# A change to a kernel

A Trainium2 kernel in raw Bass. Each change is traced through the code before it is run; then its result is given, and at the end why.

## The inputs

From the reference program:

~~~python
kernel_name = 'mk_adaln_d1_jaxref_r2_8c51b6'
~~~

The reference program's inputs, by name, type and shape:

~~~text
L0_attn_x: float32 [1, 8192, 512]
L0_attn_A: float32 [512, 16, 16]
L0_attn_Bm: float32 [512, 16]
L0_attn_Cm: float32 [512, 16]
L0_attn_Dm: float32 [512]
L0_attn_ln_w: float32 [512]
L0_attn_ln_b: float32 [512]
L0_attn_W_out: float32 [512, 512]
L0_attn_b_out: float32 [512]
L0_ffn_Win: float32 [512, 64]
L0_ffn_bin_: float32 [64]
L0_ffn_W1: float32 [64, 16]
L0_ffn_b1: float32 [64, 16]
L0_ffn_W2: float32 [64, 16]
L0_ffn_b2: float32 [64]
L0_ffn_Wout: float32 [64, 512]
L0_ffn_bout: float32 [512]
L0_c: float32 [1, 512]
L0_wmod: float32 [512, 3072]
~~~

## The kernel

This version passes the check below. Parts that the changes do not touch are left out, as marked.

~~~python
import numpy as np
import concourse.bass as bass
from concourse import mybir
from contextlib import ExitStack
P = 128
D = 512
T = 8192
NS = 16
L = P
# ... lines 10 to 26 stand in the diff
EPS = 1e-5
TPS = 4
NT = NC // TPS
TPU = 2
NU = NC // TPU
UW = TPU * P
XS = 8
FP = 2
LAG = 4
RELU_RING = 4
# ... lines 37 to 43 stand in the diff
                     Win_in, bin_in, W1_in, b1_in, W2_in, b2_in, Wout_in, bout_in, c_in, wmod_in, out):
    f32 = mybir.dt.float32
    bf16 = mybir.dt.bfloat16
    ALU = mybir.AluOpType
    ACT = mybir.ActivationFunctionType
    AX = mybir.AxisListType
    kscr = nc.dram_tensor("kernel_taps", [D, 2 * L], f32, kind="Internal").ap()
# ... lines 51 to 53 left out
    with ctx:
        def sb(name, shape, dt=f32):
            return ctx.enter_context(nc.sbuf_tensor(name, shape, dt))
        def sem(name):
# ... lines 58 to 69 stand in the diff
        mask8 = sb("mask8", [P, GC])
        par = sb("par", [P, 2])
        ST = sb("ST", [P, 3, NC])
        ccol = sb("ccol", [P, QB])
        DmT = sb("DmT", [P, QB])
        cbsb = sb("cbsb", [P, 2 * QB])
        lnwb = sb("lnwb", [P, 2 * QB])
        bs6 = sb("bs6", [P, 4, 6])
        half_neg = sb("half_neg", [P, 8])
# ... lines 79 to 106 stand in the diff
        part = C0[:, 1024:1280].bitcast(bf16)
        WoutN = C0[:, 1280:1792]
        WoutS = GB
        WinS = sb("WinS", [P, QB, M])
# ... lines 111 to 121 left out
        PS = ctx.enter_context(nc.psum_tensor("PS", [P, 8, 512], f32))
        def pv_ps(r):
            return PS[:, 2 * r:2 * r + 2, :].rearrange("p b (s w) -> p (b s) w", w=128)
        def w_ps(r):
            return PS[:, 4 + r, :].rearrange("p (g w) -> p g w", w=64)
        S = {}
# ... lines 128 to 136 left out
        ld_wm = [sem(f"ld_wm{j}") for j in range(6)]
        x_ld = [sem(f"x_ld{r}") for r in range(XR)]
        t_ld = [sem(f"t_ld{r}") for r in range(3)]
        xc_ld = [sem(f"xc_ld{r}") for r in range(XS)]
# ... lines 141 to 148 stand in the diff
            with nc.allow_non_contiguous_dma(reason="columns of a few hundred elements"):
                sp.dma_start(ccol[:, :], c_in[0].rearrange("(k p) -> p k", p=P)).then_inc(S["ld_c"], 16)
                sp.dma_start(bcn[0:64, :], Bm_in.rearrange("(g c) n -> g (c n)", c=GC)).then_inc(S["ld_bc"], 16)
                sp.dma_start(bcn[64:128, :], Cm_in.rearrange("(g c) n -> g (c n)", c=GC)).then_inc(S["ld_bc"], 16)
                wv = wmod_in.rearrange("(k p) n -> p k n", p=P)
                for i in range(2):
# ... lines 155 to 163 stand in the diff
                sp.dma_start(lnwb[:, QB:], lnb_in.rearrange("(k p) -> p k", p=P)).then_inc(S["ld_small"], 16)
            def load_x(c):
                if c >= XR:
                    sp.wait_ge(S["xh_r"], c - XR + 1)
                sp.dma_start(xst[:, c % XR, :], x_t[:, c, :]).then_inc(x_ld[c % XR], 16)
# ... lines 169 to 175 stand in the diff
                    sp.dma_start(b2row, bout_in.partition_broadcast(P)).then_inc(S["ld_w"], 16)
                    for r in range(2):
                        sp.dma_start(WoutN[64 * r:64 * r + 64, :], Wout_in).then_inc(S["ld_w"], 16)
                        for dst, src in ((W1c, W1_in), (b1c, b1_in), (W2c, W2_in)):
# ... lines 180 to 219 stand in the diff
                sp.wait_ge(S["x3_r"], TPU * (u + 1))
                sp.dma_start(out_t[:, u * TPU:(u + 1) * TPU, :], xr[b]).then_inc(x_st[b], 16)
                if u + XS < NU:
                    sp.wait_ge(x_st[b], 16 * (u // XS + 1))
# ... lines 224 to 227 left out
        def _(gp):
            nch = [0]
            def chain(ins):
                nch[0] += 1
                ins.then_inc(S["pchain"], 1)
                gp.wait_ge(S["pchain"], nch[0])
# ... lines 234 to 244 left out
            def rstd_of(var, mean, rstd, nmr, w, done):
                chain(gp.tensor_scalar(rstd, var, EPS, 0.0, ALU.add, ALU.add))
                chain(gp.tensor_tensor(rstd, rstd, half_neg[:, 0:w], ALU.pow))
                chain(gp.tensor_tensor(nmr, mean, rstd, ALU.mult))
                gp.tensor_scalar(nmr, nmr, -1.0, 0.0, ALU.mult, ALU.add).then_inc(done, 1)
            def scale_x(c):
                gp.wait_ge(S["xh_r"], c + 1)
# ... lines 252 to 289 stand in the diff
                    gp.wait_ge(S["yh_r"], TPS * (v - 1))
                rstd_of(mvy[:, :, 1], mvy[:, :, 0], sy[:, v % 2, 0, :], sy[:, v % 2, 1, :], TPS, S["yr_r"])
            def residual(u):
                gp.wait_ge(xc_ld[u % XS], 16 * (u // XS + 1))
# ... lines 294 to 315 left out
        def _(act):
# ... lines 317 to 320 left out
            act.wait_ge(S["bct_ev"], 1)
            def normalise_x(c):
                act.wait_ge(S["rst_r"], c // LNB + 1)
                if c == 0:
# ... lines 325 to 368 stand in the diff
                act.wait_ge(S["yr_r"], v + 1)
                if u >= 1:
                    act.wait_ge(S["ty_mm"], 2 * u)
                for t in range(TPU):
# ... lines 373 to 424 left out
        def _(dve):
            nch = [0]
            def chain(ins):
                nch[0] += 1
                ins.then_inc(S["dchain"], 1)
                dve.wait_ge(S["dchain"], nch[0])
# ... lines 431 to 436 left out
            def mod_rows(which):
                for i in which:
                    j = MOD_ORDER[i]
                    dve.wait_ge(S["mod_mm"], i + 1)
                    src = PS[:, 6 + i % 2, :]
                    if j == 1:
                        dve.tensor_scalar(CA1, src, 1.0, None, ALU.add).then_inc(S["mod_ev"], 1)
                    elif j == 0:
                        dve.tensor_copy(SA, src).then_inc(S["mod_ev"], 1)
                    elif j in (2, 5):
                        row = GA if j == 2 else GB
                        dve.tensor_scalar(sgn, src, 0.0, 2.0, ALU.is_ge, ALU.mult)
                        chain(dve.tensor_scalar(row, src, -1.0, 0.25, ALU.mult, ALU.max))
                        chain(dve.tensor_tensor(row, row, src, ALU.max))
                        ins = dve.scalar_tensor_tensor(out=row, in0=sgn, scalar=-1.0, in1=row, op0=ALU.add, op1=ALU.mult)
                        ins.then_inc(S["mod_ev"], 1)
                        dve.wait_ge(S["mod_ev"], i + 1)
                    elif j == 4:
                        dve.tensor_scalar(cbsb[:, 0:QB], src[:, 0:QB], 1.0, None, ALU.add).then_inc(S["mod_ev"], 1)
                    else:
                        dve.tensor_copy(cbsb[:, QB:], src[:, 0:QB]).then_inc(S["mod_ev"], 1)
            def stats_x(c):
                dve.wait_ge(x_ld[c % XR], 16 * (c // XR + 1))
                if c >= 4:
                    dve.wait_ge(S["bn_r"], c - 3)
                chain(dve.bn_stats(bs6[:, c % 4, :], xst[:, c % XR, :]))
                dve.bn_aggr(ST[:, 0:2, c], bs6[:, c % 4, :]).then_inc(S["bn_r"], 1)
# ... lines 464 to 528 stand in the diff
            for q in range(QB):
                dve.tensor_scalar(WinS[:, q, :], WinS[:, q, :], cbsb[:, q:q + 1], None, ALU.mult).then_inc(S["dchain"], 1)
            dve.tensor_tensor(b1row, b1row, SA, ALU.add).then_inc(S["dchain"], 1)
            dve.tensor_tensor(b2row, b2row, GB, ALU.mult).then_inc(S["dchain"], 1)
            dve.tensor_tensor(Grow, CA1, GA, ALU.mult).then_inc(S["dchain"], 1)
            nch[0] += 1 + QB + 3
            dve.wait_ge(S["dchain"], nch[0])
# ... lines 536 to 542 stand in the diff
                    chain(dve.tensor_copy(up, part))
                    if i == 0:
                        chain(dve.tensor_scalar(acc, up, ident[:, i:i + 1], None, ALU.mult))
                    else:
# ... lines 547 to 584 left out
            def ffn(p, hs):
                g = gS[:, p % 2, :]
                for h in hs:
# ... lines 588 to 593 left out
                    else:
                        dve.wait_ge(S["ffn_r"], n)
                        ins = dve.scalar_tensor_tensor(out=g, in0=rr[:, h % RELU_RING, :], scalar=W2c[:, h:h + 1],
# ... lines 597 to 623 left out
        def _(pe):
# ... lines 625 to 629 left out
            def mod_row(i):
# ... lines 631 to 633 left out
                if j in (3, 4):
                    for q in range(QB):
                        for k in range(QB):
                            mm = pe.matmul(PS[:, 6 + i % 2, q:q + 1], w[:, k, q * P:(q + 1) * P], ccol[:, k:k + 1],
                                           start=(k == 0), stop=(k == QB - 1))
                else:
                    for k in range(QB):
                        mm = pe.matmul(PS[:, 6 + i % 2, :], crep[:, k, :], w[:, k, :], start=(k == 0), stop=(k == QB - 1))
# ... lines 642 to 749 stand in the diff
            def t_y(u, b):
                pe.wait_ge(S["yh_r"], TPU * (u + 1))
                if u >= 1:
                    pe.wait_ge(S["gelu_r"], QB * (u - 1) + 2 * (b + 1))
                for q in (2 * b, 2 * b + 1):
                    for t in range(TPU):
                        i = (q % 2) * UW + t * P
                        mm = pe.transpose(PS[:, b, i:i + P], hatY[:, t, q * P:(q + 1) * P], ident[:, :])
# ... lines 758 to 768 left out
            def t_x(u, b):
# ... lines 770 to 772 left out
                for q in (2 * b, 2 * b + 1):
                    for t in range(TPU):
                        i = (q % 2) * UW + t * P
                        mm = pe.transpose(PS[:, 4, i:i + P], hatX[:, t, q * P:(q + 1) * P], ident[:, :])
                mm.then_inc(S["tx_mm"], 1)
            def s_prod(u):
# ... lines 779 to 781 left out
                for q in range(QB):
                    for a in range(2):
                        x = x2T[:, q, :].rearrange("p (t a i) -> p a t i", a=2, i=M)[:, a, :, :]
                        mm = pe.matmul(PS[M * a:M * a + M, 5, (u % FP) * P:(u % FP + 1) * P], WinS[:, q, :], x,
# ... lines 786 to 800 left out
            for u in range(NU + LAG):
# ... lines 802 to 813 left out
                    out1(u, 1, (0, 1))
                if 1 <= u <= NU:
                    t_x(u - 1, 1)
                if u < NU:
# ... lines 818 to 829 stand in the diff
def kernel(**inputs):
    import numpy as _np
    import concourse.bacc as _bacc
    from concourse import mybir as _mybir
# ... lines 834 to 844 left out
~~~

## The check

Each version is built for the chip and then run in the instruction-level simulator with its race detector on. The run must end, and the outputs must be finite and agree with the reference within bounds. A version can fail by a data race, a semaphore race, a deadlock, NaN or inf, wrong values, a read of memory that it has not written, or a refusal by the build. The simulator fills memory that was never written with NaN and refuses most reads of bytes that still belong to an earlier tile.

## Change 1, to the kernel above

~~~diff
--- before.py
+++ after.py
@@ -10,17 +10,17 @@
 NC = T // L
 GC = P // NS
 NG = D // GC
-HALVES = 2
-HG = NG // HALVES
-HD = D // HALVES
-OCT = HG // 8
+QRT = 4
+QG = NG // QRT
+OCT = QG // 8
 LEVELS = 7
 PW = L
 H0 = L - NC
 SCANS = 6
 STEPS = LEVELS * OCT
 SSTEPS = SCANS * OCT
-HSTEPS = STEPS + SSTEPS
+LN_STEPS = 2 * STEPS
+UNITS = QG // 4
 QB = D // P
 M = 64
 INNER = 16
@@ -37,7 +37,7 @@
 XR = 10
 LNB = 4
 LNA = 7
-MODE = 5
+MODE = 2
 BDR = 4
 QD = range(0, P, 2 * NS)
 def adaln_ssm_kernel(nc, x_in, A_in, Bm_in, Cm_in, Dm_in, lnw_in, lnb_in, Wo_in, bo_in,
@@ -58,12 +58,11 @@
             return ctx.enter_context(nc.semaphore(name))
         XY = sb("XY", [P, D, NC])
         A0 = sb("arenaA", [P, 8736])
-        PV = A0[:, 0:HG * 144].rearrange("p (g w) -> p g w", w=144)
-        WP = A0[:, 4608:4608 + HG * 129].rearrange("p (g w) -> p g w", w=129)
+        PV = A0[:, 0:2 * QG * 144].rearrange("p (r g w) -> p r g w", r=2, w=144)
+        WP = A0[:, 4608:4608 + 2 * QG * 129].rearrange("p (r g w) -> p r g w", r=2, w=129)
         C0 = sb("arenaC", [P, 8192])
         BDs = C0[:, 0:1024].rearrange("p (r g m) -> p r g m", r=BDR, g=8)
         BDTs = C0[:, 1024:2048].rearrange("p (r g m) -> p r g m", r=BDR, g=8)
-        UR = C0[:, 2048:3072]
         ROWS = sb("ROWS", [P, 4, D])
         ident = sb("ident", [P, P])
         bcs = sb("bcs", [P, 256])
@@ -79,28 +78,27 @@
         CA1, SA, GA, GB = (ROWS[:, i, :] for i in range(4))
         mean_x, rstd_x, nmr_x = (ST[:, i, :] for i in range(3))
         wm_first = XY[:, 0:2 * 4 * 8, :].rearrange("p (j k r) c -> p j k (r c)", j=2, k=4)
-        wm_later = C0[:, 6144:8192].rearrange("p (k n) -> p k n", k=4)
+        wm_later = C0[:, 4608:6656].rearrange("p (k n) -> p k n", k=4)
         crep = GB.rearrange("p (k m) -> p k m", k=4)
-        sgn = C0[:, 6144:6144 + D]
+        sgn = C0[:, 6656:6656 + D]
         bcn = bcs[:, 0:128]
         BCT = bcs[:, 128:256]
-        CM = UR[:, 0:256].rearrange("p (g c) -> p g c", c=GC)
-        ksb = UR[:, 256:512]
-        ktz = UR[:, 512:1024].rearrange("p (b w) -> p b w", b=2)
-        Uring = UR.rearrange("p (r w) -> p r w", r=2)
-        BDH = UR.rearrange("p (r h c) -> p r h c", r=2, h=GC)
-        Tring = C0[:, 3072:6144].rearrange("p (r h i) -> p r h i", r=3, h=GC)
-        xst = C0[:, 3072:3072 + XR * D].rearrange("p (r d) -> p r d", r=XR)
-        zT = A0[:, 0:2048].rearrange("p (r q t) -> p r q t", r=2, q=QB)
-        x2T = A0[:, 2048:3072].rearrange("p (q t) -> p q t", q=QB)
-        hatX = A0[:, 3072:4096].rearrange("p (t d) -> p t d", t=TPU)
-        rr = A0[:, 4096:5120].rearrange("p (r t) -> p r t", r=RELU_RING)
+        CM = C0[:, 2048:2176].rearrange("p (g c) -> p g c", c=GC)
+        ksb = C0[:, 2176:2304]
+        ktz = C0[:, 2304:2560]
+        Uring = C0[:, 2560:3584].rearrange("p (r w) -> p r w", r=2)
+        BDH = C0[:, 3584:4608].rearrange("p (r h c) -> p r h c", r=2, h=GC)
+        Tring = C0[:, 4608:7680].rearrange("p (r h i) -> p r h i", r=3, h=GC)
+        xst = C0[:, 2560:2560 + XR * D].rearrange("p (r d) -> p r d", r=XR)
+        WoT = A0[:, 0:2048].rearrange("p (q d) -> p q d", q=QB)
+        WoN = A0[:, 2048:4096].rearrange("p (o d) -> p o d", o=QB)
+        zT = A0[:, 2048:4096].rearrange("p (r q t) -> p r q t", r=2, q=QB)
+        x2T = A0[:, 4096:5120].rearrange("p (q t) -> p q t", q=QB)
+        hatX = A0[:, 5120:6144].rearrange("p (t d) -> p t d", t=TPU)
+        rr = A0[:, 6144:7168].rearrange("p (r t) -> p r t", r=RELU_RING)
+        hatY = A0[:, 7168:8192].rearrange("p (t d) -> p t d", t=TPU)
         gS = GA.rearrange("p (r t) -> p r t", r=2)
-        hatY = C0[:, 0:1024].rearrange("p (t d) -> p t d", t=TPU)
-        xr = [C0[:, 1024 * i:1024 * (i + 1)].rearrange("p (t d) -> p t d", t=TPU) for i in range(1, 6)]
-        xr += [A0[:, 1024 * i:1024 * (i + 1)].rearrange("p (t d) -> p t d", t=TPU) for i in range(5, 8)]
-        WoN = C0[:, 0:2048].rearrange("p (o d) -> p o d", o=QB)
-        WoT = C0[:, 6144:8192].rearrange("p (q d) -> p q d", q=QB)
+        xr = [C0[:, 1024 * i:1024 * (i + 1)].rearrange("p (t d) -> p t d", t=TPU) for i in range(XS)]
         Grow = CA1
         tmp = SA
         b1row, b2row = C0[:, 0:512], C0[:, 512:1024]
@@ -141,8 +139,28 @@
         x_st = [sem(f"x_st{r}") for r in range(XS)]
         MOD_ORDER = [1, 0, 4, 3, 2, 5]
         H_A, H_B = range(INNER // 2), range(INNER // 2, INNER)
-        def tiles_of(n):
-            return range(NC * n // STEPS, NC * (n + 1) // STEPS)
+        def tiles_of(j):
+            return range(NC * j // LN_STEPS, NC * (j + 1) // LN_STEPS)
+        def stage(q):
+            steps = ([("level", i) for i in range(STEPS)] if q >= 2 else []) + [("taps", 0), ("taps_t", 0)]
+            steps += [("input", i) for i in range(UNITS)] + [("scan", i) for i in range(SSTEPS)]
+            if q == QRT:
+                steps = [(None, 0)]
+            for m, (kind, i) in enumerate(steps):
+                outs = range(QG * m // len(steps), QG * (m + 1) // len(steps)) if q else ()
+                yield kind, q, i, [(q - 1) * QG + g for g in outs]
+        SCHEDULE = [("level", q, i, []) for q in range(2) for i in range(STEPS)]
+        for q in range(QRT + 1):
+            SCHEDULE += list(stage(q))
+        def level_no(q, i):
+            return q * STEPS + i + (2 * SSTEPS + (q - 2) * SSTEPS if q >= 2 else 0)
+        def scan_no(q, i):
+            return (LN_STEPS + q * SSTEPS if q < 2 else level_no(q, STEPS)) + i
+        def step_before(q, k, o):
+            if k == 0:
+                return None
+            return level_no(q, (k - 1) * OCT + o) if k <= LEVELS else scan_no(q, (k - 1 - LEVELS) * OCT + o)
+        ALL_STEPS = scan_no(QRT - 1, SSTEPS)
         block = ctx.enter_context(nc.Block())
         @block.sync
         def _(sp):
@@ -155,9 +173,10 @@
                     j = MOD_ORDER[i]
                     sp.dma_start(wm_first[:, i, :, :], wv[:, :, j * D:(j + 1) * D]).then_inc(ld_wm[j], 16)
             Av = A_in.rearrange("(g c) n m -> (c n) g m", c=GC)
-            def load_A(half):
-                sp.dma_start(PV[:, :, PW:PW + NS], Av[:, half * HG:(half + 1) * HG, :]).then_inc(S["ld_A"], 16)
+            def load_A(q):
+                sp.dma_start(PV[:, q % 2, :, PW:PW + NS], Av[:, q * QG:(q + 1) * QG, :]).then_inc(S["ld_A"], 16)
             load_A(0)
+            load_A(1)
             with nc.allow_non_contiguous_dma(reason="columns of a few hundred elements"):
                 sp.dma_start(DmT[:, :], Dm_in.rearrange("(k p) -> p k", p=P)).then_inc(S["ld_small"], 16)
                 sp.dma_start(lnwb[:, 0:QB], lnw_in.rearrange("(k p) -> p k", p=P)).then_inc(S["ld_small"], 16)
@@ -169,7 +188,7 @@
             for c in range(NC):
                 load_x(c)
             def load_last_weights():
-                sp.wait_ge(S["wo_tr"], QB)
+                sp.wait_ge(S["lvl_mm"], ALL_STEPS)
                 with nc.allow_non_contiguous_dma(reason="columns of a few hundred elements"):
                     sp.dma_start(WinS[:, :, :], Win_in.rearrange("(q p) m -> p q m", p=P)).then_inc(S["ld_w"], 16)
                     sp.dma_start(b1row, bo_in.partition_broadcast(P)).then_inc(S["ld_w"], 16)
@@ -180,40 +199,38 @@
                             sp.dma_start(dst[64 * r:64 * r + 64, :], src).then_inc(S["ld_w"], 16)
                         sp.dma_start(b2c[64 * r:64 * r + 64, :], b2_in.rearrange("(m a) -> m a", a=1)).then_inc(S["ld_w"], 16)
                         sp.dma_start(binc[64 * r:64 * r + 64, :], bin_in.rearrange("(m a) -> m a", a=1)).then_inc(S["ld_w"], 16)
-            for half in range(HALVES):
-                if half:
-                    sp.wait_ge(S["o_mm"], half * HG)
-                    sp.wait_ge(S["bdh_r"], half * HG)
-                    load_A(half)
-                sp.wait_ge(S["kt_r"], half + 1)
-                sp.dma_start(kscr[half * HD:(half + 1) * HD, :].rearrange("(b p) w -> p b w", p=P), ktz).then_inc(S["k_saved"], 16)
-                sp.wait_ge(S["k_saved"], 16 * (half + 1))
-                if half == 0:
-                    sp.wait_ge(S["xy_r"], NC)
-                    for i in range(2, 6):
-                        j = MOD_ORDER[i]
-                        if i > 2:
-                            sp.wait_ge(S["mod_ev"], i)
-                        sp.dma_start(wm_later, wv[:, :, j * D:(j + 1) * D]).then_inc(ld_wm[j], 16)
-                for g in range(HG):
-                    n = half * HG + g
-                    if n >= 3:
-                        sp.wait_ge(S["t_mm"], n - 2)
-                    row = (half * HG + g) * GC
-                    src = bass.AP(kscr.tensor, row * 2 * L, [[1, P], [2 * L, GC], [1, L]])
-                    sp.dma_start(Tring[:, n % 3, :, :], src).then_inc(t_ld[n % 3], 16)
-                    if half == HALVES - 1 and g == 0:
-                        sp.wait_ge(S["lvl_mm"], HALVES * HSTEPS)
-                        sp.dma_start(WoN, Wo_in.rearrange("(o p) d -> p o d", p=P)).then_inc(S["ld_wo"], 16)
-                    if half == HALVES - 1 and g == 2:
-                        load_last_weights()
-            sp.wait_ge(S["t_mm"], NG)
-            sp.wait_ge(S["bdh_r"], NG)
+            sp.wait_ge(S["xh_r"], NC)
+            for i in range(2, 6):
+                j = MOD_ORDER[i]
+                if i > 2:
+                    sp.wait_ge(S["mod_ev"], i)
+                sp.dma_start(wm_later, wv[:, :, j * D:(j + 1) * D]).then_inc(ld_wm[j], 16)
+            sp.wait_ge(S["mod_ev"], 6)
+            for n in range(NG):
+                q, g = n // QG, n % QG
+                if g == 0:
+                    sp.wait_ge(S["k_saved"], 16 * (q + 1))
+                if n >= 3:
+                    sp.wait_ge(S["t_mm"], n - 2)
+                src = bass.AP(kscr.tensor, n * GC * 2 * L, [[1, P], [2 * L, GC], [1, L]])
+                sp.dma_start(Tring[:, n % 3, :, :], src).then_inc(t_ld[n % 3], 16)
+                if g == 2 and 1 <= q < QRT - 1:
+                    sp.wait_ge(S["o_mm"], q * QG)
+                    sp.wait_ge(S["bdh_r"], q * QG)
+                    load_A(q + 1)
+                if g == 3 and q == QRT - 1:
+                    sp.wait_ge(S["o_mm"], q * QG)
+                    sp.wait_ge(S["bdh_r"], q * QG)
+                    sp.dma_start(WoN, Wo_in.rearrange("(o p) d -> p o d", p=P)).then_inc(S["ld_wo"], 16)
+                    load_last_weights()
             def load_unit(u):
                 sp.dma_start(xr[u % XS], x_t[:, u * TPU:(u + 1) * TPU, :]).then_inc(xc_ld[u % XS], 16)
             for u in range(XS):
                 if u == 0:
                     sp.wait_ge(S["prep_r"], 2)
+                if u == 3:
+                    sp.wait_ge(S["t_mm"], NG)
+                    sp.wait_ge(S["bdh_r"], NG)
                 load_unit(u)
             for u in range(NU):
                 b = u % XS
@@ -252,38 +269,40 @@
                 if c == 0:
                     gp.wait_ge(S["mod_ev"], 1)
                 gp.tensor_tensor(XY[:, :, c], XY[:, :, c], CA1, ALU.mult).then_inc(S["xm_r"], 1)
-            for half in range(HALVES):
-                base = half * HSTEPS
-                for n in range(STEPS):
-                    if half == 0:
-                        for c in tiles_of(n):
-                            c1 = 0 if c == 0 else c + 2
-                            if c1 % LNB == 0 and c1 < NC:
-                                gp.wait_ge(S["bn_r"], c1 + LNB)
-                                cc = slice(c1, c1 + LNB)
-                                rstd_of(rstd_x[:, cc], mean_x[:, cc], rstd_x[:, cc], nmr_x[:, cc], LNB, S["rst_r"])
-                            if c >= 1:
-                                scale_x(c - 1)
-                    if n == 1:
-                        if half == 0:
-                            gp.wait_ge(S["bct_ev"], 1)
-                        else:
-                            gp.wait_ge(S["o_mm"], half * HG)
-                        cb = BCT[:, 64 + half * HG:64 + (half + 1) * HG].unsqueeze(2).to_broadcast([P, HG, GC])
-                        gp.tensor_tensor(CM, cb, mask8[:, :].unsqueeze(1).to_broadcast([P, HG, GC]), ALU.mult).then_inc(S["cm_r"], 1)
-                        gp.memset(ktz, 0.0).then_inc(S["kz_r"], 1)
-                if half == 0:
-                    scale_x(NC - 1)
-                gp.wait_ge(S["u_mm"], 8 * (half + 1))
-                gp.memset(BDH[:, :, :, 0:1], 0.0).then_inc(S["bz_r"], 1)
-                for g in range(HG):
-                    n = half * HG + g
-                    if g % 8 == 0:
-                        gp.wait_ge(S["scan_h"], half * SSTEPS + SSTEPS - OCT + g // 8 + 1)
-                    if g >= 2:
-                        gp.wait_ge(S["o_mm"], n - 1)
-                    gp.tensor_tensor(BDH[:, g % 2, :, 1:NC], PV[:, g, H0:H0 + NC - 1].unsqueeze(1).to_broadcast([P, GC, NC - 1]),
-                                     mask8[:, :].unsqueeze(2).to_broadcast([P, GC, NC - 1]), ALU.mult).then_inc(S["bdh_r"], 1)
+            def c_mats(q):
+                if q == 0:
+                    gp.wait_ge(S["bct_ev"], 1)
+                else:
+                    gp.wait_ge(S["k_mm"], q)
+                cb = BCT[:, 64 + q * QG:64 + (q + 1) * QG].unsqueeze(2).to_broadcast([P, QG, GC])
+                gp.tensor_tensor(CM, cb, mask8[:, :].unsqueeze(1).to_broadcast([P, QG, GC]), ALU.mult).then_inc(S["cm_r"], 1)
+            def state_mats(n):
+                q, g = n // QG, n % QG
+                if g % 8 == 0:
+                    gp.wait_ge(S["scan_h"], (q + 1) * SSTEPS - OCT + g // 8 + 1)
+                if n >= 2:
+                    gp.wait_ge(S["o_mm"], n - 1)
+                gp.tensor_tensor(BDH[:, n % 2, :, 1:NC], PV[:, q % 2, g, H0:H0 + NC - 1].unsqueeze(1).to_broadcast([P, GC, NC - 1]),
+                                 mask8[:, :].unsqueeze(2).to_broadcast([P, GC, NC - 1]), ALU.mult).then_inc(S["bdh_r"], 1)
+            gp.memset(ktz[:, L:], 0.0).then_inc(S["kz_r"], 1)
+            c_mats(0)
+            for kind, q, i, outs in SCHEDULE:
+                if kind == "level" and q < 2:
+                    for c in tiles_of(q * STEPS + i):
+                        c1 = 0 if c == 0 else c + 2
+                        if c1 % LNB == 0 and c1 < NC:
+                            gp.wait_ge(S["bn_r"], c1 + LNB)
+                            cc = slice(c1, c1 + LNB)
+                            rstd_of(rstd_x[:, cc], mean_x[:, cc], rstd_x[:, cc], nmr_x[:, cc], LNB, S["rst_r"])
+                        if c >= 1:
+                            scale_x(c - 1)
+                    if q * STEPS + i == LN_STEPS - 1:
+                        scale_x(NC - 1)
+                        gp.memset(BDH[:, :, :, 0:1], 0.0).then_inc(S["bz_r"], 1)
+                if kind == "scan" and i == 0 and q + 1 < QRT:
+                    c_mats(q + 1)
+                for n in outs:
+                    state_mats(n)
             def rstd_y(v):
                 gp.wait_ge(S["yst"], v + 1)
                 if v >= 2:
@@ -325,44 +344,47 @@
                     act.wait_ge(S["mod_mm"], 2)
                 act.activation(XY[:, :, c], xst[:, c % XR, :], ACT.Identity, scale=rstd_x[:, c:c + 1],
                                bias=nmr_x[:, c:c + 1]).then_inc(S["xh_r"], 1)
-            for half in range(HALVES):
-                base = half * HSTEPS
-                if half:
-                    act.wait_ge(S["o_mm"], half * HG)
-                    act.wait_ge(S["bdh_r"], half * HG)
-                act.activation(PV[:, :, PW - 1], BCT[:, half * HG:(half + 1) * HG], ACT.Copy).then_inc(S["v0_r"], 1)
-                act.activation(WP[:, :, L], BCT[:, 64 + half * HG:64 + (half + 1) * HG], ACT.Copy).then_inc(S["v0_r"], 1)
-                for c in tiles_of(0) if half == 0 else ():
-                    normalise_x(c)
-                for n in range(STEPS):
-                    if half == 0 and n + 1 < STEPS:
-                        for c in tiles_of(n + 1):
+            def first_columns(q):
+                if q >= 2:
+                    act.wait_ge(S["o_mm"], (q - 1) * QG)
+                    act.wait_ge(S["bdh_r"], (q - 1) * QG)
+                act.activation(PV[:, q % 2, :, PW - 1], BCT[:, q * QG:(q + 1) * QG], ACT.Copy).then_inc(S["v0_r"], 1)
+                act.activation(WP[:, q % 2, :, L], BCT[:, 64 + q * QG:64 + (q + 1) * QG], ACT.Copy).then_inc(S["v0_r"], 1)
+            for c in tiles_of(0):
+                normalise_x(c)
+            for kind, q, i, outs in SCHEDULE:
+                if kind == "level":
+                    if i == 0:
+                        first_columns(q)
+                    if q < 2:
+                        j = q * STEPS + i + 1
+                        for c in tiles_of(j) if j < LN_STEPS else ():
                             normalise_x(c)
-                    k, o, r, w = n // OCT, n % OCT, (base + n) % 2, 2 ** (n // OCT)
-                    act.wait_ge(S["lvl_mm"], base + n + 1)
-                    act.activation(PV[:, 8 * o:8 * o + 8, PW:PW + NS], pv_ps(r)[:, :, w:w + NS], ACT.Copy)
-                    act.activation(PV[:, 8 * o:8 * o + 8, PW - 2 * w:PW - w], pv_ps(r)[:, :, 0:w], ACT.Copy)
-                    act.activation(WP[:, 8 * o:8 * o + 8, L + 1 - 2 * w:L + 1 - w], w_ps(r)[:, :, 0:w], ACT.Copy).then_inc(S["lvl_ev"], 1)
-                for q in range(8):
-                    n = 8 * half + q
+                    k, o, n = i // OCT, i % OCT, level_no(q, i)
+                    r, w, og = n % 2, 2 ** k, slice(8 * o, 8 * o + 8)
+                    act.wait_ge(S["lvl_mm"], n + 1)
+                    act.activation(PV[:, q % 2, og, PW:PW + NS], pv_ps(r)[:, :, w:w + NS], ACT.Copy)
+                    act.activation(PV[:, q % 2, og, PW - 2 * w:PW - w], pv_ps(r)[:, :, 0:w], ACT.Copy)
+                    act.activation(WP[:, q % 2, og, L + 1 - 2 * w:L + 1 - w], w_ps(r)[:, :, 0:w], ACT.Copy).then_inc(S["lvl_ev"], 1)
+                elif kind == "input":
+                    n = UNITS * q + i
                     act.wait_ge(S["ut_mm"], n + 1)
-                    if q == 0:
-                        act.wait_ge(S["k_saved"], 16 * (half + 1))
-                    if q >= 2:
+                    if n >= 2:
                         act.wait_ge(S["u_mm"], n - 1)
-                    act.activation(Uring[:, q % 2, :], PS[:, 6 + q % 2, :], ACT.Copy).then_inc(S["ut_ev"], 1)
-                for i in range(SSTEPS):
-                    k, o, n = i // OCT, i % OCT, base + STEPS + i
-                    r = n % 2
+                    act.activation(Uring[:, n % 2, :], PS[:, 4 + i % 2, :], ACT.Copy).then_inc(S["ut_ev"], 1)
+                    if i == 0:
+                        act.wait_ge(S["kt_r"], q + 1)
+                        act.dma_start(kscr[q * P:(q + 1) * P, :], ktz).then_inc(S["k_saved"], 16)
+                elif kind == "scan":
+                    k, o, n = i // OCT, i % OCT, scan_no(q, i)
+                    og = slice(8 * o, 8 * o + 8)
                     act.wait_ge(S["lvl_mm"], n + 1)
                     if k == 0:
-                        act.activation(WP[:, 8 * o:8 * o + 8, 0], w_ps(r)[:, :, 0], ACT.Copy)
-                    act.activation(PV[:, 8 * o:8 * o + 8, PW:PW + NS], pv_ps(r)[:, :, NC:NC + NS], ACT.Copy).then_inc(S["lvl_ev"], 1)
-                for g in range(HG):
-                    n = half * HG + g
+                        act.activation(WP[:, q % 2, og, 0], w_ps(n % 2)[:, :, 0], ACT.Copy)
+                    act.activation(PV[:, q % 2, og, PW:PW + NS], pv_ps(n % 2)[:, :, NC:NC + NS], ACT.Copy).then_inc(S["lvl_ev"], 1)
+                for n in outs:
                     act.wait_ge(S["t_mm"], n + 1)
-                    d = n * GC
-                    act.activation(XY[:, d:d + GC, :], PS[:, g % 4, :].rearrange("p (h c) -> p h c", h=GC),
+                    act.activation(XY[:, n * GC:(n + 1) * GC, :], PS[:, 6 + n % 2, :].rearrange("p (h c) -> p h c", h=GC),
                                    ACT.Copy).then_inc(S["y_ev"], 1)
             def yhat(u):
                 v = u * TPU // TPS
@@ -464,65 +486,71 @@
             def shift_x(c):
                 dve.wait_ge(S["xm_r"], c + 1)
                 dve.tensor_tensor(XY[:, :, c], XY[:, :, c], SA, ALU.add).then_inc(S["xy_r"], 1)
-            def power_mats(half, k, o, n):
+            def power_mats(q, k, o, n):
                 if k == 0:
                     if o == 0:
-                        dve.wait_ge(S["ld_A"], 16 * (half + 1))
+                        dve.wait_ge(S["ld_A"], 16 * (q + 1))
                 else:
-                    dve.wait_ge(S["lvl_ev"], n - OCT + 1)
+                    dve.wait_ge(S["lvl_ev"], step_before(q, k, o) + 1)
                 if n >= BDR:
                     dve.wait_ge(S["lvl_mm"], n - BDR + 1)
-                src = PV[:, 8 * o:8 * o + 8, PW:PW + NS].unsqueeze(2).to_broadcast([P, 8, 2, NS])
+                src = PV[:, q % 2, 8 * o:8 * o + 8, PW:PW + NS].unsqueeze(2).to_broadcast([P, 8, 2, NS])
                 msk = par[:, :].unsqueeze(1).unsqueeze(3).to_broadcast([P, 8, 2, NS])
                 dve.tensor_tensor(BDs[:, n % BDR, :, :].rearrange("p g (a m) -> p g a m", m=NS), src, msk,
                                   ALU.mult).then_inc(S["bd_r"], 1)
                 dve.wait_ge(S["bd_r"], n + 1)
                 dve.transpose(BDTs[:, n % BDR, :, :], BDs[:, n % BDR, :, :]).then_inc(S["bdt_r"], 1)
-            for half in range(HALVES):
-                base = half * HSTEPS
-                for n in range(STEPS):
-                    if n == 0 and half == 0:
-                        for c in range(LNA):
-                            stats_x(c)
-                        mod_rows(range(2))
-                    power_mats(half, n // OCT, n % OCT, base + n)
-                    if half == 0:
-                        for c in tiles_of(n):
+            def scan_add(q, i):
+                k, o, n = i // OCT, i % OCT, scan_no(q, i)
+                w = 2 ** k
+                dve.wait_ge(S["lvl_ev"], n + 1)
+                st = PV[:, q % 2, 8 * o:8 * o + 8, H0 + w:H0 + NC]
+                dve.tensor_tensor(st, st, pv_ps(n % 2)[:, :, 0:NC - w], ALU.add).then_inc(S["scan_h"], 1)
+            for c in range(LNA):
+                stats_x(c)
+            mod_rows(range(2))
+            for kind, q, i, outs in SCHEDULE:
+                if kind == "level":
+                    power_mats(q, i // OCT, i % OCT, level_no(q, i))
+                    if q < 2:
+                        for c in tiles_of(q * STEPS + i):
                             if c + LNA < NC:
                                 stats_x(c + LNA)
                             if c >= 2:
                                 shift_x(c - 2)
-                if half == 0:
-                    for c in (NC - 2, NC - 1):
-                        shift_x(c)
-                dve.wait_ge(S["k_mm"], half + 1)
-                dve.tensor_copy(ksb, PS[:, 6, 0:HD]).then_inc(S["k_sb"], 1)
-                dve.wait_ge(S["kt_mm"], half + 1)
-                dve.wait_ge(S["kz_r"], half + 1)
-                if half == 0:
-                    dve.wait_ge(S["ld_small"], 48)
-                chain(dve.tensor_copy(ktz[:, :, 0:L], PS[:, 7, 0:HD].rearrange("p (b w) -> p b w", b=2)))
-                dve.tensor_tensor(ktz[:, :, L - 1], ktz[:, :, L - 1], DmT[:, 2 * half:2 * half + 2], ALU.add).then_inc(S["kt_r"], 1)
-                for q in range(8):
-                    n = 8 * half + q
-                    dve.wait_ge(S["u_mm"], n + 1)
-                    ps = PS[:, q % 4, :].rearrange("p (g a c) -> p g a c", g=4, a=2)
-                    st = PV[:, 4 * q:4 * q + 4, H0:H0 + NC]
+                        if q * STEPS + i == LN_STEPS - 1:
+                            for c in (NC - 2, NC - 1):
+                                shift_x(c)
+                elif kind == "taps":
+                    dve.wait_ge(S["k_mm"], q + 1)
+                    dve.tensor_copy(ksb, PS[:, 0, 0:P]).then_inc(S["k_sb"], 1)
+                elif kind == "taps_t":
+                    dve.wait_ge(S["kt_mm"], q + 1)
+                    if q == 0:
+                        dve.wait_ge(S["ld_small"], 48)
+                    else:
+                        dve.wait_ge(S["k_saved"], 16 * q)
+                    chain(dve.tensor_copy(ktz[:, 0:L], PS[:, 1, 0:P]))
+                    dve.tensor_tensor(ktz[:, L - 1:L], ktz[:, L - 1:L], DmT[:, q:q + 1], ALU.add).then_inc(S["kt_r"], 1)
+                elif kind == "input":
+                    dve.wait_ge(S["u_mm"], UNITS * q + i + 1)
+                    ps = PS[:, i, :].rearrange("p (g a c) -> p g a c", g=4, a=2)
+                    st = PV[:, q % 2, 4 * i:4 * i + 4, H0:H0 + NC]
                     chain(dve.tensor_scalar(st, ps[:, :, 0, :], par[:, 0:1], None, ALU.mult))
                     dve.scalar_tensor_tensor(out=st, in0=ps[:, :, 1, :], scalar=par[:, 1:2], in1=st, op0=ALU.mult,
                                              op1=ALU.add).then_inc(S["u_ev"], 1)
-                dve.wait_ge(S["u_ev"], 8 * (half + 1))
-                for i in range(SSTEPS):
-                    k, o, n = i // OCT, i % OCT, base + STEPS + i
-                    power_mats(half, LEVELS + k, o, n)
+                    dve.wait_ge(S["u_ev"], UNITS * q + i + 1)
+                elif kind == "scan":
+                    power_mats(q, LEVELS + i // OCT, i % OCT, scan_no(q, i))
                     if i >= 1:
-                        scan_add(dve, S, PV, pv_ps, half, base, i - 1, ALU)
-                    if half == 0 and i % MODE == MODE - 1 and i // MODE < 4:
+                        scan_add(q, i - 1)
+                    if i == SSTEPS - 1:
+                        scan_add(q, i)
+                    if q == 0 and i % MODE == MODE - 1 and i // MODE < 4:
                         mod_rows((2 + i // MODE,))
-                scan_add(dve, S, PV, pv_ps, half, base, SSTEPS - 1, ALU)
             for q in range(QB):
                 dve.wait_ge(S["wo_tr"], q + 1)
-                dve.tensor_tensor(WoT[:, q, :], PS[:, 6 + q % 2, :], GA, ALU.mult).then_inc(S["wo_ev"], 1)
+                dve.tensor_tensor(WoT[:, q, :], PS[:, q, :], GA, ALU.mult).then_inc(S["wo_ev"], 1)
             dve.wait_ge(S["ld_w"], 16 * 15)
             dve.wait_ge(S["prep_mm"], 1)
             dve.tensor_tensor(binc, binc, PS[:, 5, 0:1], ALU.add).then_inc(S["dchain"], 1)
@@ -536,7 +564,7 @@
             chain(dve.scalar_tensor_tensor(out=b1c, in0=W1c, scalar=binc, in1=b1c, op0=ALU.mult, op1=ALU.add))
             chain(dve.tensor_tensor(WoutS, WoutN, GB, ALU.mult))
             chain(dve.tensor_tensor(b1row, b1row, GA, ALU.mult))
-            up, acc = PS[:, 7, :], tmp
+            up, acc = PS[:, 4, :], tmp
             for rest, dst in ((b1row, bias1[:, :]), (b2row, bias2)):
                 for i in range(3):
                     chain(dve.tensor_copy(part, rest))
@@ -642,108 +670,121 @@
                 mm.then_inc(S["mod_mm"], 1)
             mod_row(0)
             mod_row(1)
-            for half in range(HALVES):
-                base = half * HSTEPS
-                pe.wait_ge(S["v0_r"], 2 * (half + 1))
-                if half:
-                    pe.wait_ge(S["y_ev"], half * HG)
-                for n in range(STEPS):
-                    k, o, r, w = n // OCT, n % OCT, (base + n) % 2, 2 ** (n // OCT)
-                    b = (base + n) % BDR
-                    pe.wait_ge(S["bdt_r"], base + n + 1)
-                    if base + n >= 2:
-                        pe.wait_ge(S["lvl_ev"], base + n - 1)
-                    for j in range(8):
-                        g = 8 * o + j
+            def level(q, i):
+                k, o, n = i // OCT, i % OCT, level_no(q, i)
+                r, w, b = n % 2, 2 ** k, n % BDR
+                if i == 0:
+                    pe.wait_ge(S["v0_r"], 2 * (q + 1))
+                    if q >= 2:
+                        pe.wait_ge(S["scan_h"], q * SSTEPS)
+                pe.wait_ge(S["bdt_r"], n + 1)
+                if n >= 2:
+                    pe.wait_ge(S["lvl_ev"], n - 1)
+                if k:
+                    pe.wait_ge(S["lvl_ev"], step_before(q, k, o) + 1)
+                for j in range(8):
+                    g = 8 * o + j
+                    for e in QD:
+                        pe.matmul(pv_ps(r)[e:e + 32, j, 0:w + NS], BDTs[e:e + 32, b, j, :], PV[e:e + 32, q % 2, g, PW - w:PW + NS],
+                                  start=True, stop=True)
+                    for e in QD:
+                        mm = pe.matmul(w_ps(r)[e:e + 32, j, 0:w], BDs[e:e + 32, b, j, :], WP[e:e + 32, q % 2, g, L + 1 - w:L + 1],
+                                       start=True, stop=True)
+                mm.then_inc(S["lvl_mm"], 1)
+            def taps(q):
+                pe.wait_ge(S["lvl_ev"], level_no(q, STEPS - 1) + 1)
+                pe.wait_ge(S["cm_r"], q + 1)
+                if q:
+                    pe.wait_ge(S["scan_h"], q * SSTEPS)
+                for g in range(QG):
+                    mm = pe.matmul(PS[:, 0, g * GC:(g + 1) * GC], PV[:, q % 2, g, 0:L], CM[:, g, :], start=True, stop=True)
+                mm.then_inc(S["k_mm"], 1)
+            def taps_transposed(q):
+                pe.wait_ge(S["k_sb"], q + 1)
+                if q == 0:
+                    pe.wait_ge(S["kz_r"], 1)
+                pe.transpose(PS[:, 1, 0:P], ksb, ident[:, :]).then_inc(S["kt_mm"], 1)
+            def input_mats(q, i):
+                if i >= 2:
+                    pe.wait_ge(S["ut_ev"], UNITS * q + i - 1)
+                for j in range(4):
+                    mm = pe.transpose(PS[:, 4 + i % 2, j * P:(j + 1) * P], PV[:, q % 2, 4 * i + j, 0:L], ident[:, :])
+                mm.then_inc(S["ut_mm"], 1)
+            def inputs(q, i):
+                n = UNITS * q + i
+                if q == 0 and i == 0:
+                    pe.wait_ge(S["xy_r"], NC)
+                pe.wait_ge(S["ut_ev"], n + 1)
+                pe.wait_ge(S["kt_r"], q + 1)
+                for j in range(4):
+                    for e in range(4):
+                        d = (q * QG + 4 * i + j) * GC + 2 * e
+                        mm = pe.matmul(PS[32 * e:32 * e + 32, i, j * P:(j + 1) * P],
+                                       Uring[:, n % 2, j * P + 32 * e:j * P + 32 * e + 32], XY[:, d:d + 2, :], start=True, stop=True)
+                mm.then_inc(S["u_mm"], 1)
+            def scan(q, i):
+                k, o, n = i // OCT, i % OCT, scan_no(q, i)
+                r, b = n % 2, n % BDR
+                if i == 0:
+                    pe.wait_ge(S["u_ev"], UNITS * (q + 1))
+                pe.wait_ge(S["bdt_r"], n + 1)
+                if i >= 2:
+                    pe.wait_ge(S["scan_h"], q * SSTEPS + i - 1)
+                for j in range(8):
+                    g = 8 * o + j
+                    for e in QD:
+                        mm = pe.matmul(pv_ps(r)[e:e + 32, j, 0:NS + NC], BDTs[e:e + 32, b, j, :], PV[e:e + 32, q % 2, g, H0:PW + NS],
+                                       start=True, stop=True)
+                    if k == 0:
                         for e in QD:
-                            pe.matmul(pv_ps(r)[e:e + 32, j, 0:w + NS], BDTs[e:e + 32, b, j, :], PV[e:e + 32, g, PW - w:PW + NS],
-                                      start=True, stop=True)
-                        for e in QD:
-                            mm = pe.matmul(w_ps(r)[e:e + 32, j, 0:w], BDs[e:e + 32, b, j, :], WP[e:e + 32, g, L + 1 - w:L + 1],
+                            mm = pe.matmul(w_ps(r)[e:e + 32, j, 0:1], BDs[e:e + 32, b, j, :], WP[e:e + 32, q % 2, g, L:L + 1],
                                            start=True, stop=True)
-                    mm.then_inc(S["lvl_mm"], 1)
-                pe.wait_ge(S["lvl_ev"], base + STEPS)
-                pe.wait_ge(S["cm_r"], half + 1)
-                for g in range(HG):
-                    mm = pe.matmul(PS[:, 6, g * GC:(g + 1) * GC], PV[:, g, 0:L], CM[:, g, :], start=True, stop=True)
-                mm.then_inc(S["k_mm"], 1)
-                pe.wait_ge(S["k_sb"], half + 1)
-                for b in range(2):
-                    mm = pe.transpose(PS[:, 7, b * P:(b + 1) * P], ksb[:, b * P:(b + 1) * P], ident[:, :])
-                mm.then_inc(S["kt_mm"], 1)
-                pe.wait_ge(S["kt_r"], half + 1)
-                def input_mats(q):
-                    n = 8 * half + q
-                    if q >= 2:
-                        pe.wait_ge(S["ut_ev"], n - 1)
-                    for i in range(4):
-                        mm = pe.transpose(PS[:, 6 + q % 2, i * P:(i + 1) * P], PV[:, 4 * q + i, 0:L], ident[:, :])
-                    mm.then_inc(S["ut_mm"], 1)
-                if half == 0:
-                    pe.wait_ge(S["xy_r"], NC)
-                input_mats(0)
-                for q in range(8):
-                    n = 8 * half + q
-                    if q < 7:
-                        input_mats(q + 1)
-                    pe.wait_ge(S["ut_ev"], n + 1)
-                    if q >= 4:
-                        pe.wait_ge(S["u_ev"], n - 3)
-                    for i in range(4):
-                        for e in range(4):
-                            d = (half * HG + 4 * q + i) * GC + 2 * e
-                            mm = pe.matmul(PS[32 * e:32 * e + 32, q % 4, i * P:(i + 1) * P],
-                                           Uring[:, q % 2, i * P + 32 * e:i * P + 32 * e + 32], XY[:, d:d + 2, :],
-                                           start=True, stop=True)
-                    mm.then_inc(S["u_mm"], 1)
-                pe.wait_ge(S["u_ev"], 8 * (half + 1))
-                for i in range(SSTEPS):
-                    k, o, n = i // OCT, i % OCT, base + STEPS + i
-                    r, b = n % 2, n % BDR
-                    pe.wait_ge(S["bdt_r"], n + 1)
-                    if i >= 2:
-                        pe.wait_ge(S["scan_h"], half * SSTEPS + i - 1)
-                    for j in range(8):
-                        g = 8 * o + j
-                        for e in QD:
-                            mm = pe.matmul(pv_ps(r)[e:e + 32, j, 0:NS + NC], BDTs[e:e + 32, b, j, :], PV[e:e + 32, g, H0:PW + NS],
-                                           start=True, stop=True)
-                        if k == 0:
-                            for e in QD:
-                                mm = pe.matmul(w_ps(r)[e:e + 32, j, 0:1], BDs[e:e + 32, b, j, :], WP[e:e + 32, g, L:L + 1],
-                                               start=True, stop=True)
-                    mm.then_inc(S["lvl_mm"], 1)
-                    if half == 0 and i % MODE == MODE - 1 and i // MODE < 4:
+                mm.then_inc(S["lvl_mm"], 1)
+            def outputs(n):
+                q, g = n // QG, n % QG
+                if n == 0:
+                    pe.wait_ge(S["bz_r"], 1)
+                    pe.wait_ge(S["mod_ev"], 6)
+                if n >= 2:
+                    pe.wait_ge(S["y_ev"], n - 1)
+                pe.wait_ge(S["bdh_r"], n + 1)
+                pe.matmul(PS[:, 6 + n % 2, :], WP[:, q % 2, g, 0:L], BDH[:, n % 2, :, :], start=True, stop=False,
+                          skip_group_check=True).then_inc(S["o_mm"], 1)
+                pe.wait_ge(t_ld[n % 3], 16 * (n // 3 + 1))
+                for h in range(GC):
+                    mm = pe.matmul(PS[:, 6 + n % 2, h * NC:(h + 1) * NC], Tring[:, n % 3, h, :], XY[:, n * GC + h, :],
+                                   start=False, stop=(h == GC - 1), skip_group_check=True)
+                mm.then_inc(S["t_mm"], 1)
+            for kind, q, i, outs in SCHEDULE:
+                if kind == "level":
+                    level(q, i)
+                elif kind == "taps":
+                    taps(q)
+                elif kind == "taps_t":
+                    taps_transposed(q)
+                    input_mats(q, 0)
+                elif kind == "input":
+                    if i + 1 < UNITS:
+                        input_mats(q, i + 1)
+                    inputs(q, i)
+                elif kind == "scan":
+                    scan(q, i)
+                    if q == 0 and i % MODE == MODE - 1 and i // MODE < 4:
                         mod_row(2 + i // MODE)
-                pe.wait_ge(S["scan_h"], (half + 1) * SSTEPS)
-                if half == HALVES - 1:
-                    pe.wait_ge(S["ld_wo"], 16)
-                    for q in range(QB):
-                        if q >= 2:
-                            pe.wait_ge(S["wo_ev"], q - 1)
-                        for o in range(QB):
-                            mm = pe.transpose(PS[:, 6 + q % 2, o * P:(o + 1) * P], WoN[:, o, q * P:(q + 1) * P], ident[:, :])
-                        mm.then_inc(S["wo_tr"], 1)
-                for g in range(HG):
-                    n = half * HG + g
-                    if half == HALVES - 1 and g == HG // 2:
+                for n in outs:
+                    outputs(n)
+                    if n == NG - QG // 2:
+                        pe.wait_ge(S["ld_wo"], 16)
+                        for q1 in range(QB):
+                            for o in range(QB):
+                                mm = pe.transpose(PS[:, q1, o * P:(o + 1) * P], WoN[:, o, q1 * P:(q1 + 1) * P], ident[:, :])
+                            mm.then_inc(S["wo_tr"], 1)
                         pe.wait_ge(S["ld_w"], 16 * 15)
                         for r in range(2):
-                            for q in range(QB):
-                                mm = pe.matmul(PS[64 * r:64 * r + 64, 5, 0:1], WinS[:, q, :], cbsb[:, 4 + q:5 + q], start=(q == 0), stop=(q == QB - 1))
+                            for q1 in range(QB):
+                                mm = pe.matmul(PS[64 * r:64 * r + 64, 5, 0:1], WinS[:, q1, :], cbsb[:, 4 + q1:5 + q1],
+                                               start=(q1 == 0), stop=(q1 == QB - 1))
                         mm.then_inc(S["prep_mm"], 1)
-                    if g >= 4:
-                        pe.wait_ge(S["y_ev"], n - 3)
-                    pe.wait_ge(S["bdh_r"], n + 1)
-                    if g == 0:
-                        pe.wait_ge(S["bz_r"], half + 1)
-                    pe.matmul(PS[:, g % 4, :], WP[:, g, 0:L], BDH[:, g % 2, :, :], start=True, stop=False,
-                              skip_group_check=True).then_inc(S["o_mm"], 1)
-                    pe.wait_ge(t_ld[n % 3], 16 * (n // 3 + 1))
-                    for h in range(GC):
-                        mm = pe.matmul(PS[:, g % 4, h * NC:(h + 1) * NC], Tring[:, n % 3, h, :], XY[:, n * GC + h, :],
-                                       start=False, stop=(h == GC - 1), skip_group_check=True)
-                    mm.then_inc(S["t_mm"], 1)
             pe.wait_ge(S["wo_ev"], QB)
             pe.wait_ge(S["y_ev"], NG)
             pe.wait_ge(S["prep_r"], 2)
@@ -818,12 +859,6 @@
                     out1(u, 1, (2, 3))
                 if u % 2 == 0 and 2 <= u <= NU:
                     s_prod(u - 1)
-def scan_add(dve, S, PV, pv_ps, half, base, i, ALU):
-    k, o, n = i // OCT, i % OCT, base + STEPS + i
-    w = 2 ** k
-    dve.wait_ge(S["lvl_ev"], n + 1)
-    st = PV[:, 8 * o:8 * o + 8, H0 + w:H0 + NC]
-    dve.tensor_tensor(st, st, pv_ps(n % 2)[:, :, 0:NC - w], ALU.add).then_inc(S["scan_h"], 1)
 _INS = ['L0_attn_x', 'L0_attn_A', 'L0_attn_Bm', 'L0_attn_Cm', 'L0_attn_Dm', 'L0_attn_ln_w', 'L0_attn_ln_b',
         'L0_attn_W_out', 'L0_attn_b_out', 'L0_ffn_Win', 'L0_ffn_bin_', 'L0_ffn_W1', 'L0_ffn_b1', 'L0_ffn_W2',
         'L0_ffn_b2', 'L0_ffn_Wout', 'L0_ffn_bout', 'L0_c', 'L0_wmod']
~~~

### Trace

1. Hunks in order.
 - Constants: `QRT = 4`, `QG = 16`, `OCT = 2`, `STEPS = 14`, `SSTEPS = 12`, `LN_STEPS = 28`, `UNITS = 4`, `MODE = 2`.
 - Arena A: `PV` and `WP` gain a ring axis r=2. `WoT`, `WoN`, `zT`, `x2T`, `hatX`, `rr`, `hatY` move.
 - Arena C: `CM`, `ksb`, `ktz`, `Uring`, `BDH`, `Tring`, `xst`, `wm_later`, `sgn`, `xr` move.
 - `SCHEDULE`, `level_no`, `scan_no`, `step_before` added.
 - SP: `load_A` per quarter, weight loads, `Tring` loop, `WoN` load. The taps store moves to the ACT queue.
 - Pool: `c_mats`, `state_mats` interleaved.
 - ACT: level, input, scan and output evacuations.
 - DVE: `power_mats`, `scan_add`, taps, inputs. `up` moves to bank 4.
 - PE: levels (banks 0-5), taps (0), taps transposed (1), input transposes (4, 5), inputs (0-3), outputs (6, 7), Wo transposes (0-3).

2. Numbering. `level_no(0)` is 0..13, `level_no(1)` 14..27, `scan_no(0)` 28..39, `scan_no(1)` 40..51, `level_no(2)` 52..65, `scan_no(2)` 66..77, `level_no(3)` 78..91, `scan_no(3)` 92..103. `ALL_STEPS` is 104. The schedule visits level 0, level 1, stage 0, stage 1, stage 2 (levels then scans), stage 3, so the numbers follow its order.

3. Space. `PV` takes 2·16·144 = 4608 columns and `WP` 2·16·129 = 4128, ending at 8736, the arena's size. In arena C, `CM` ends at 2176, `ksb` 2304, `ktz` 2560, `Uring` 3584, `BDH` 4608, `Tring` 7680, within 8192. No arena grows.

4. Does `xst` (2560..7680) still hold x when `wm_later`, `Uring` or `BDH` is written? SP waits `sp.wait_ge(S["xh_r"], NC)` before `wm_later`. Pool zeroes `BDH` column 0 after `scale_x(NC - 1)`, which waits xh_r 64. `Uring` is written by ACT only after its wait for `ut_mm`, which PE gives behind DVE's `k_sb`; DVE gives that after `shift_x(NC - 1)`, behind xm_r 64 and so xh_r 64. `bn_stats` reads precede normalisation through `rst_r`. This closes.

5. Modulation rows in scan 0: i = 1, 3, 5, 7 give rows 2..5 on both PE and DVE. Row i+1's weights are loaded after mod_ev i+1. At i=3, PE needs scan_h 2; DVE gave it in iteration 2 (`scan_add(q, 1)`). No cycle. Outputs use banks 6 and 7 only after `pe.wait_ge(S["mod_ev"], 6)`. The wait lines at the head of `mod_row` are left out.

6. SP progress. At n=18 (q=1, g=2) SP needs t_mm 16, then o_mm 16 and bdh_r 16, all from stage 1, then issues `load_A(2)`. Stage 2's first level needs ld_A 48. At n=34, t_mm 32 comes from stage 2, then `load_A(3)`. At n=51, t_mm 49 comes from stage 4, where no levels or scans remain. No deadlock is visible.

7. PSUM handover from levels to taps, q=0. PE's last level is n=27; it waits `lvl_ev` n-1 = 26, and `step_before(1, 6, 1)` is 25, again giving 26. Then `taps(0)` waits `pe.wait_ge(S["lvl_ev"], level_no(q, STEPS - 1) + 1)`, which is 14, and `cm_r` 1, which Pool gives at the start. It then writes `PS[:, 0, g * GC:...]`, columns 0..127 of bank 0.
 Question: is ACT's evacuation of n=26 done? `pv_ps(0)` is banks 0 and 1, and with w=64 ACT reads slot 0 columns 0..79 of bank 0. Only lvl_ev 27 says that read finished.
 Does bdt_r 28 imply it? `power_mats` for n=27 waits lvl_ev 26 and lvl_mm 24. DVE's `shift_x` in step 26 goes to c=58, needing xh_r 59, given before ACT's step 26. So nothing orders the two. ACT even normalises tiles 61..63 before evacuating n=26.
 The removed code waited `base + STEPS`, every level then issued; the new value covers quarter 0 only, though quarter 1's levels run in between. The Trainium skill's PSUM page says that TensorE writing and ScalarE reading one bank and quadrant at once raises a collision, without arbitration.

8. The same gap in other quarters. For q=1, `scan_h` 12 is also waited; `scan_add(0, 11)` waits lvl_ev 40, so bank 0 is free. For q=2 and 3 the level is the newest step, and its lvl_ev covers everything. Only q=0 is exposed. There, `input_mats(0, 0)` into bank 4 and `input_mats(0, 1)` into bank 5 also precede any wait on lvl_ev 27 or 28. They follow the k_sb round trip, which does not involve ACT's evacuations of steps 26 and 27.

9. Stage-internal PSUM. Inputs write banks 0..3 after kt_r, so bank 0 and 1 taps are read. Scan i=0 waits u_ev for all four units. Scan i≥2 waits `scan_h`, which follows lvl_ev. Level 2 waits scan_h 24. These close.

10. Single `ktz`: DVE waits `k_saved` 16·q before rewriting; PE reads kscr only through SP's `Tring` loads after `k_saved` 16(q+1). Row slice `q * P` matches `n * GC`, since QG·GC = 128. Columns 128..255 are zeroed by Pool once; PE waits kz_r 1 before k_sb's transpose, and kt_r follows from that. Closed.

11. The `WoN` load. `WoN = A0[:, 2048:4096]`. `PV` has r stride 16·144 = 2304, so r=1 is columns 2304..4607, and quarter 3 uses q % 2 = 1. SP issues the load at n=51 after `o_mm` 48 and `bdh_r` 48: this retires quarter 2 (r=0) only.
 Does anyone still read r=1? `state_mats(n)` for n=48..63 reads `PV[:, q % 2, g, H0:H0 + NC - 1]`. For g=4 that is 2304 + 576 + 64 = 2944 onward, inside `WoN`. At the issue, t_mm is at least 49, so Pool may be near n=50. Reads for n=52..57 are unordered with the DMA: a data race.

12. Can Pool be ahead on some schedule? After `outputs(56)` PE executes `pe.wait_ge(S["ld_wo"], 16)`. `state_mats(58)` needs o_mm 57, which PE gives for outputs(56); `state_mats(59)` needs o_mm 58, given by `outputs(57)`, after the load has landed. For g=11 the read is 2304 + 1584 + 64 = 3952..4014, below 4096. So `state_mats(59)` always reads Wo instead of the scanned state. Correction to the reach: g=12 starts at 4096, just outside. `WoT` (0..2047) lies in r=0, which is retired.

13. Weighing. Two faults. In time order, `taps(0)` into bank 0 against ACT's unordered read of step 26 comes first; then the `WoN` DMA over live quarter-3 states, which is unordered with n=52..57 and certainly corrupts n=59. With a race detector on, the unordered accesses should stop the run before the outputs are compared, so a data race is forecast, with wrong values as the fallback.

Verdict before the run: it fails with a data race (chance of passing: 3 in 100).

### Result

The version failed with a data race.

~~~text
PsumBankConflict: PSUM bank conflict (core 0): PE WRITE(PS) and the earlier Activation READ(PS) both use PSUM bank 0, partitions 0-31, and nothing orders them: the earlier instruction is Activation instruction #150 and engine PE is only synchronized with Activation instructions through #145.
Prior Instruction I-1981 : ACT Activation out=[dt.float32@arenaA_set+2304:[[8736, 128], [144, 8], [1, 64]]] in=[dt.float32@PS_set:[[4096, 128], [128, 8], [1, 64]], 0, 1, 0] func=ActivationFunctionType.Copy 
Current Instruction I-8437 :  PE Matmult wait:S[cm_r]>=1 out=[dt.float32@PS_set:[[4096, 128], [1, 8]]] in=[dt.float32@arenaC_set+2048:[[8192, 128], [1, 8]], dt.float32@arenaA_set:[[8736, 128], [1, 128]]] start_tensor_calc=True stop_tensor_calc=True tile_size=(128, 128) tile_position=(0, 0) 
~~~

## Trying a fix

Step 7 found it: PE I-8437, waiting cm_r, is `taps(0)` in bank 0; Activation #150, I-1981 (arenaA+2304, width 64), is level 26's evacuation, beyond synchronized #145. PE must wait for all 28 early levels. Steps 11 and 12's `WoN` overlap needs retired columns: `WP` r=0.

~~~diff
--- before.py
+++ after.py
@@ -92,5 +92,5 @@
         xst = C0[:, 2560:2560 + XR * D].rearrange("p (r d) -> p r d", r=XR)
         WoT = A0[:, 0:2048].rearrange("p (q d) -> p q d", q=QB)
-        WoN = A0[:, 2048:4096].rearrange("p (o d) -> p o d", o=QB)
+        WoN = A0[:, 4608:6656].rearrange("p (o d) -> p o d", o=QB)
         zT = A0[:, 2048:4096].rearrange("p (r q t) -> p r q t", r=2, q=QB)
         x2T = A0[:, 4096:5120].rearrange("p (q t) -> p q t", q=QB)
@@ -693,5 +693,5 @@
                 mm.then_inc(S["lvl_mm"], 1)
             def taps(q):
-                pe.wait_ge(S["lvl_ev"], level_no(q, STEPS - 1) + 1)
+                pe.wait_ge(S["lvl_ev"], max(LN_STEPS, level_no(q, STEPS - 1) + 1))
                 pe.wait_ge(S["cm_r"], q + 1)
                 if q:
~~~

Waiting for lvl_ev 28 frees banks 0 to 5 before the taps and input transposes; ACT reaches it without the taps, so no cycle appears. `WoN` ends at 6656, inside retired `WP` r=0 (4608..6671), and o_mm 48 covers its readers. It now precedes `x2T`, `hatX` and `rr`; their first writers likely follow PE's transposes. Left-out lines and another hidden ordering gap remain the risk. Chance of passing: 80 in 100.

The patched version passed the check.

The patched version passed in the simulator; it was not run on a chip. The wait of 28 cures the PSUM fault and also orders `input_mats` in banks 4 and 5. It gives up only `taps(0)` overlapping the last early evacuations. Moving `WoN` removes the overlap of steps 11 and 12, but no run tested that hunk alone. The forecast guessed from left-out lines when `x2T`, `hatX` and `rr` are first written. No other place to mend shows.

## Why change 1 failed

The rule: the Trainium skill's PSUM page says that TensorE writing and ScalarE reading one bank × quadrant at once collide without arbitration. Before the change, PE waited for the evacuation of every level issued so far, and the taps wrote bank 6, which no level used; the change moved them into bank 0.

A chip is exposed too: where the accesses overlap, the page gives `PSUM_COLLISION` and mostly wrong data for the reader, here what ACT copies into quarter 1's `PV`. Whether they overlap in a given run is not known.

The trace in hindsight. Step 7 decided it, and the result bears it out. Step 11's "n=52..57" is a correct part of a wider range: at the load SP knows only bdh_r 48 and t_mm 49, so `state_mats` 49 to 58 are unordered with it.

The first run stopped before the `WoN` overlap and step 8's banks 4 and 5. The patched version has neither: `WoN` lies in `WP` r=0, whose last readers o_mm 48 covers, and the wait of 28 precedes those transposes. Step 5 rested partly on the left-out head of `mod_row`, as it said.

To carry over. When a schedule is re-ordered so that another quarter's steps run between a producer and its consumer, recount each wait against the last step that used the same PSUM bank, not only the last step of the consumer's own quarter. When a ring axis is added to an arena, recheck which slot each later alias covers.
